# A change to a kernel

A Trainium2 kernel in raw Bass. Each change is traced through the code before it is run; then its result is given, and at the end why.

## The inputs

From the reference program:

~~~python
kernel_name = 'mk_flamingo_gated_d2_seqx_r8_f6c735'
~~~

The reference program's inputs, by name, type and shape:

~~~text
x: float32 [32, 64, 256]
ctx_512: float32 [32, 64, 64]
g_xattn: float32 [2]
g_ffn: float32 [2]
L0_xattn_q_norm_w: float32 [256]
L0_xattn_k_norm_w: float32 [64]
L0_xattn_w_out: float32 [256, 256]
L0_ffn_router_scale: float32 [256]
L0_ffn_gate_w: float32 [256, 8]
L0_ffn_gate_up: float32 [8, 256, 512]
L0_ffn_down: float32 [8, 256, 256]
L0_ffn_per_expert_scale: float32 [8]
L1_xattn_Wq: float32 [2048, 256]
L1_xattn_w_kc_q: float32 [16, 128, 192]
L1_xattn_w_kc_kv: float32 [16, 128, 64]
L1_xattn_W_qr: float32 [16, 192, 64]
L1_xattn_W_kr: float32 [16, 64, 64]
L1_xattn_Wo: float32 [256, 2048]
L1_ffn_gate_w: float32 [256, 768]
L1_ffn_up_w: float32 [256, 768]
L1_ffn_down_w: float32 [768, 256]
L1_ffn_gate_scale: float32 [768]
L1_ffn_up_scale: float32 [768]
L1_ffn_down_scale: float32 [256]
~~~

## The kernel

This version passes the check below. Parts that the changes do not touch are left out, as marked.

~~~python
import concourse.bass as bass
from concourse import mybir
from contextlib import ExitStack
FP32 = mybir.dt.float32
F32R = mybir.dt.float32r
BF16 = mybir.dt.bfloat16
I32 = mybir.dt.int32
U32 = mybir.dt.uint32
ALU = mybir.AluOpType
ACT = mybir.ActivationFunctionType
AX = mybir.AxisListType
B, S, C, DCTX = 32, 64, 256, 64
P = 128
NT = B * S // P
NBLK, TPB = NT // 4, 4
BT = TPB * P
CT = C // P
H, HD, KVH = 16, 16, 4
NE, ED = 8, 256
KD, DCQ, R = 128, 192, 64
# ... lines 21 to 66 left out
def stack_kernel(nc, a, out):
    top = ExitStack()
    def scope(stack, phase=""):
        def sb(name, shape, dt=FP32):
            return stack.enter_context(nc.sbuf_tensor(phase + name, shape, dt))
# ... lines 72 to 76 left out
    with top:
        sb, _, _ = scope(top)
        g = {
# ... lines 80 to 82 left out
            "mhi": sb("m_hi", [P, CT, H * DCTX], F32R),
            "mlo": sb("m_lo", [P, CT, H * DCTX], F32R),
            "pm": sb("p_out", [P, H // 2, C]),
# ... lines 86 to 123 left out
def setup_phase(nc, a, g, sb, pb, sem):
# ... lines 125 to 147 left out
    with nc.Block() as block:
# ... lines 149 to 192 left out
        def _(dve):
# ... lines 194 to 202 left out
            for w, nh, cw, sw in ((qw, H, g["cqw"], g["sqw"]), (kw, KVH, ckw, skw)):
# ... lines 204 to 245 left out
def attn0_phase(nc, a, g, sb, pb, sem):
    ident = g["const"][:, C_ID:C_ID + P]
    VW = HD + 1
    HH = H // 2
# ... lines 250 to 255 left out
    kbd = sb("k_blockdiag", [P, 4, 4, S])
    pr_ = sb("probs", [P, H, S])
    pT = sb("probsT", [P, H // 2, P])
    vbd = sb("v_blockdiag", [P, 2, KVH, 2 * VW])
    on = sb("heads_out", [P, H, HD])
    oT = sb("heads_outT", [P, 2, P])
    mx = sb("score_max", [P, H])
    rec = sb("sum_recip", [P, H])
    stage = sb("moe_stage", [P, 1536])
    ps_s = pb("ps_scores", [P, 2, 512])
    ps_pT = pb("ps_probsT", [P, H // 2, P])
# ... lines 267 to 270 left out
    pso = ps_o[:, 0:H * VW]
# ... lines 272 to 274 left out
    s_sh, s_pr, s_pT, s_pTe = sem("scores_shifted"), sem("probs_ready"), sem("probs_transposed"), sem("probsT_in_sbuf")
# ... lines 276 to 278 left out
    with nc.Block() as block:
# ... lines 280 to 293 left out
        def _(pool):
# ... lines 295 to 300 left out
            def repeat_k(t, first=False):
                if not first:
# ... lines 303 to 305 left out
            def values(t, first=False):
                if not first:
# ... lines 308 to 317 left out
            repeat_k(0, first=True)
# ... lines 319 to 321 left out
            def step(t, first=False):
                repeat_k(t + 2)
                rotate(t + 2)
                values(t, first)
            step(0, first=True)
# ... lines 327 to 336 left out
        def _(dve):
# ... lines 338 to 342 left out
            def rope_sum(t, first=False):
                dve.wait_ge(s_qc, t + 1)
                dve.wait_ge(s_rot, 2 * (t + 1))
                if not first:
                    dve.wait_ge(s_qkT, t)
                nc.vector.tensor_tensor(qr[:], qc[:], qs[:], ALU.add).then_inc(s_qr, 1)
            def shift(t, j):
                n = 2 * t + j + 1
                if not isinstance(n, int):
                    n = dve.snap(n)
                dve.wait_ge(s_sc, n)
                hs = slice(HH * j, HH * (j + 1))
                sv = ps_s[:, j].rearrange("p (h k) -> p h k", k=S)
                nc.vector.tensor_reduce(mx[:, hs], sv, AX.X, ALU.max).then_inc(s_mx, 1)
                dve.wait_ge(s_mx, n)
                nc.vector.tensor_tensor(pr_[:, hs], sv, bc(mx[:, hs], 2, S), ALU.subtract).then_inc(s_sh, 1)
# ... lines 359 to 371 left out
            rope_sum(0, first=True)
            rope_norm(1)
            rope_sum(1)
            shift(0, 0)
            shift(0, 1)
            def step(t, first=False, rope=True, scores=True):
                if rope:
                    rope_norm(t + 2)
                if scores:
                    shift(t + 1, 0)
                if rope:
                    rope_sum(t + 2)
                if scores:
                    shift(t + 1, 1)
                if not first:
                    residual(t - 1)
                finish(t)
            step(0, first=True)
# ... lines 390 to 392 left out
            step(NT - 1, rope=False, scores=False)
            residual(NT - 1)
        @block.scalar
        def _(act):
# ... lines 397 to 404 left out
            def exps(t, j):
                act.wait_ge(s_sh, 2 * t + j + 1)
                hs = slice(HH * j, HH * (j + 1))
                nc.scalar.activation(pr_[:, hs], pr_[:, hs], ACT.Exp, scale=float(HD) ** -0.5).then_inc(s_pr, 1)
            def probsT(t):
                act.wait_ge(s_pT, t + 1)
                nc.scalar.activation(pT[:], ps_pT[:], ACT.Copy).then_inc(s_pTe, 1)
# ... lines 412 to 417 left out
            def step(t, first=False, scores=True, keys=True):
                probsT(t)
                if not first:
                    headsT(t - 1)
                if scores:
                    exps(t + 1, 0)
                    exps(t + 1, 1)
# ... lines 425 to 427 left out
            exps(0, 0)
            exps(0, 1)
            qk(1)
            step(0, first=True)
# ... lines 432 to 439 left out
            step(15, scores=False, keys=False)
            headsT(15)
        @block.tensor
        def _(pe):
# ... lines 444 to 452 left out
            def scores(t):
                pe.wait_ge(s_qkE, t + 1)
                for g2 in range(2):
                    nc.tensor.matmul(ps_s[:, g2], g["identb"][:], g["maskb"][:], start=True, stop=False,
                                     skip_group_check=True)
                    for b2 in range(2):
                        for ct in range(2):
                            o = ct * 256
                            last = nc.tensor.matmul(ps_s[64 * b2:64 * b2 + 64, g2, o:o + 256],
                                                    qT[64 * g2:64 * g2 + 64, ct, 64 * b2:64 * b2 + 64],
                                                    kbd[64 * g2:64 * g2 + 64, 2 * ct + b2],
                                                    start=False, stop=True, skip_group_check=True)
                    last.then_inc(s_sc, 1)
            def probsT(t):
                pe.wait_ge(s_pr, 2 * t + 2)
                for q in range(H // 2):
                    last = nc.tensor.transpose(ps_pT[:, q], pr_[:, 2 * q:2 * q + 2].rearrange("p h k -> p (h k)"), ident)
                last.then_inc(s_pT, 1)
            def heads(t):
                pe.wait_ge(s_pTe, t + 1)
                pe.wait_ge(s_vb, t + 1)
                for b2 in range(2):
                    for q in range(H // 2):
# ... lines 476 to 486 left out
            def project(t):
                pe.wait_ge(s_oTe, t + 1)
                for c in range(2):
                    last = nc.tensor.matmul(ps_y[:, 0:C], oT[:, c], g["woutT"][:, c], start=(c == 0), stop=(c == 1))
                last.then_inc(s_y, 1)
            def step(t, first=False, next_scores=True, keys=True):
                probsT(t)
                if not first:
                    headsT(t - 1)
                if next_scores:
                    scores(t + 1)
                if not first:
                    project(t - 1)
# ... lines 500 to 504 left out
            scores(0)
            qkT(1)
            step(0, first=True)
# ... lines 508 to 512 left out
            project(NT - 1)
def moe_phase(nc, a, g, sb, pb, sem):
# ... lines 515 to 559 left out
    with nc.Block() as block:
# ... lines 561 to 580 left out
        def _(dve):
# ... lines 582 to 586 left out
            def low(k):
                dve.wait_ge(s_yh, k + 1)
                nc.vector.tensor_tensor(ylo[:], ps_t[:], yhi[:].bitcast(FP32), ALU.subtract).then_inc(s_yl, 1)
            def shift(k):
                link = Link(dve, s_rt, k * STEPS)
                r2 = bc(g["r2"][:, bass.ds(TPB * k, TPB)], 2, NE)
                dve.wait_ge(s_lg, k + 1)
                lv = ps_t[:, 0, 0:TPB * 2 * NE].rearrange("p (u j e) -> p j u e", j=2, e=NE)
                link(nc.vector.tensor_tensor(c1[:], lv[:, 0], r2, ALU.mult))
                link(nc.vector.tensor_tensor(lg[:], lv[:, 1], r2, ALU.mult))
                link(nc.vector.tensor_tensor(lg[:], lg[:], c1[:], ALU.add))
                link(nc.vector.tensor_reduce(m4[:], lg[:], AX.X, ALU.max))
                nc.vector.tensor_tensor(lg[:], lg[:], bc(m4[:], 2, NE), ALU.subtract).then_inc(s_rx, 1)
# ... lines 600 to 666 left out
            def block_(k, last=False):
                for e in range(NE - 1):
                    act_(k, e + 1, 0)
                    act_(k, e + 1, 1)
                    if e == NE - 2 and not last:
                        low(k + 1)
# ... lines 673 to 678 left out
                else:
                    shift(k + 1)
# ... lines 681 to 689 left out
            low(0)
            act_(0, 0, 0)
            act_(0, 0, 1)
            shift(0)
# ... lines 694 to 699 left out
        def _(act):
            def high(k):
                act.wait_ge(s_yt, k + 1)
                nc.scalar.activation(yhi[:], ps_t[:], ACT.Copy).then_inc(s_yh, 1)
# ... lines 704 to 728 left out
            def block_(k, last=False):
# ... lines 730 to 732 left out
                if not last:
                    high(k + 1)
                    router(k + 1)
                    act_(k + 1, 0)
            high(0)
# ... lines 738 to 743 left out
        def _(pe):
            whi, wlo = g["whi"], g["wlo"]
            def yT(k):
                for u in range(TPB):
                    pe.wait_ge(s_yn, TPB * k + (u + 1))
                    for c in range(CT):
                        last = nc.tensor.transpose(ps_t[:, c, u * P:(u + 1) * P], y[:, u, c * P:(c + 1) * P], ident)
                last.then_inc(s_yt, 1)
# ... lines 752 to 760 left out
            def up(k, e, first=False):
                for f in range(2):
                    if not first:
                        pe.wait_ge(s_ac, 2 * NE * k + 2 * (e - 1) + (f + 1))
                    for ps, o in ((ps_g[f], f * P), (ps_u[f], ED + f * P)):
                        for j, (w, yy) in enumerate(split_passes((whi, yhi), (wlo, ylo))):
                            for c in range(CT):
                                last = nc.tensor.matmul(ps[:], w[:, e, c * 512 + o:c * 512 + o + P], yy[:, c],
                                                        start=(j + c == 0), stop=(j == 2 and c == 1))
                    last.then_inc(s_gu, 1)
            def down(k, e, first=False):
                pe.wait_ge(s_al, 2 * NE * k + 2 * (e + 1))
                for u in range(TPB):
                    if not first and u % 2 == 0:
                        pe.wait_ge(s_mix, TPB * NE * k + TPB * (e - 1) + (u + 2))
                    for j, (w, aa) in enumerate(split_passes((whi, ahi), (wlo, alo))):
                        for f in range(2):
                            last = nc.tensor.matmul(ps_d[:, u], aa[:, e % 2, f, u * P:(u + 1) * P],
                                                    w[:, e, 1024 + f * C:1024 + (f + 1) * C],
                                                    start=(j + f == 0), stop=(j == 2 and f == 1))
                    if u % 2:
                        last.then_inc(s_dn, 1)
            def products(k, e):
                heads = [(h, h // 2, h % 2) for h in range(GH)]
                if e == 0:
                    pe.wait_ge(s_wl, 16 * LOADS * (k + 1))
                    pe.wait_ge(s_rt, STEPS * k + 2)
                    for t in range(2):
                        for h in range(GH):
                            last = nc.tensor.transpose(ps_t[0:96, t, h * KD:(h + 1) * KD],
                                                       wkcq[:, h, 96 * t:96 * t + 96], ident)
                elif e == 1:
                    pe.wait_ge(s_me, ME * k + 1)
                    for h, pr, h2 in heads:
                        for t in range(2):
                            nc.tensor.matmul(ps_t[64 * h2:64 * h2 + 64, 0, pr * KD:(pr + 1) * KD],
                                                    wqr[:, t, h], kcqT[:, t, h], start=(t == 0), stop=(t == 1))
                    for pr in range(2):
                        last = nc.tensor.transpose(ps_t[:, 1, pr * DCTX:(pr + 1) * DCTX],
                                                   wkr[:, 2 * pr:2 * pr + 2, :].rearrange("p h r -> p (h r)"),
                                                   ident[0:DCTX, 0:DCTX])
                elif e == 2:
                    pe.wait_ge(s_me, ME * k + 3)
                    for h in range(GH):
                        for ot in range(2):
                            o = (h % 2) * C + ot * P
                            last = nc.tensor.transpose(ps_t[:, h // 2, o:o + P], wo[:, ot, h * KD:(h + 1) * KD], ident)
                elif e == 3:
                    pe.wait_ge(s_me, ME * k + 4)
                    for h, pr, h2 in sorted(heads, key=lambda v: v[2]):
                        last = nc.tensor.matmul(ps_t[:, h2, pr * DCTX:(pr + 1) * DCTX], a1T[64 * h2:64 * h2 + 64, pr],
                                                krT[64 * h2:64 * h2 + 64, pr], start=True, stop=True)
                elif e == 4:
                    pe.wait_ge(s_me, ME * k + 5)
                    for h, pr, h2 in heads:
                        nc.tensor.matmul(ps_t[64 * h2:64 * h2 + 64, 1, pr * C:(pr + 1) * C], wkv[:, h], woT[:, h],
                                         start=True, stop=True)
                    for ct in range(CT):
                        for h, pr, h2 in heads:
                            o = (ct * GH + h) * DCTX
                            last = nc.tensor.matmul(ps_t[:, 0, o:o + DCTX], wq[:, h, ct * P:(ct + 1) * P], a2[:, h2, pr],
                                                    start=True, stop=True)
                else:
                    return
                last.then_inc(s_mt, 1)
            def block_(k, first=False, last=False):
                for e in range(NE):
                    if e + 1 < NE:
                        up(k, e + 1)
                        products(k, e)
                    elif not last:
                        logits(k + 1)
                        up(k + 1, 0)
                    if e == NE - 2 and not last:
                        pe.wait_ge(s_me, ME * (k + 1))
                        yT(k + 1)
                    down(k, e, first and e == 0)
            yT(0)
            pe.wait_ge(s_yl, 1)
            up(0, 0, first=True)
            logits(0)
            block_(0, first=True)
            with pe.Fori(1, NBLK - 1) as k:
                block_(k)
            block_(NBLK - 1, last=True)
def attn1_phase(nc, a, g, sb, pb, sem):
    ident = g["const"][:, C_ID:C_ID + P]
    NP = H // 2
    HH = H // 2
    y = sb("y", [P, TPB, C])
    yhi = sb("yT_hi", [P, CT, BT], F32R)
    ylo = sb("yT_lo", [P, CT, BT], F32R)
# ... lines 853 to 859 stand in the diff
    clo = sb("ctxT_lo", [P, 2, NP, 2, S], F32R)
    pmhi = sb("p_out_hi", [P, NP, C], F32R)
    pmlo = sb("p_out_lo", [P, NP, C], F32R)
    mx = sb("score_max", [P, H])
    sm = sb("prob_sum", [P, H])
    rec = sb("sum_recip", [P, H])
    raw = sb("ffn_raw", [P, 3 * 1536])
    QN = 3 * 1536 // NBLK
    p2 = sb("power_of_two", [P, QN])
    rnd = sb("rounded", [P, QN])
    ps_s = pb("ps_scores", [P, 2, 512])
    ps_pT = pb("ps_probsT", [P, NP, P])
    ps_c = pb("ps_ctxT", [P, 2, 512])
    ps_y = pb("ps_y", [P, 512])
    ps_k = pb("ps_kvT", [P, 512])
    s_v, s_raw, s_q8 = sem("dve_step"), sem("raw_loaded"), sem("fp8_step")
    s_yn, s_yt, s_yh, s_yl = sem("y_normed"), sem("y_transposed"), sem("y_hi"), sem("y_lo")
    s_q, s_qe = sem("q_ready"), sem("q_in_sbuf")
    s_kb, s_kT, s_kTe = sem("kv_ready"), sem("kv_transposed"), sem("kvT_in_sbuf")
    s_sc, s_mx, s_sh, s_ex, s_sum, s_rec, s_pr = (sem("scores_ready"), sem("max_ready"), sem("scores_shifted"),
                                                  sem("exp_ready"), sem("sum_ready"), sem("recip_ready"), sem("probs_ready"))
    s_pT, s_pTe, s_c, s_y = (sem("probs_transposed"), sem("probsT_in_sbuf"), sem("ctx_ready"),
                             sem("y_ready"))
    s_x, s_yf = sem("x_updated"), sem("y_bank_free")
    s_ch, s_cl, s_ph, s_pl = sem("ctx_hi"), sem("ctx_lo"), sem("p_out_hi"), sem("p_out_lo")
    QSTEPS = 6
    with nc.Block() as block:
        @block.sync
        def _(sp):
            for j, (name, t) in enumerate((("L1_ffn_gate_w", 2), ("L1_ffn_up_w", 2), ("L1_ffn_down_w", 6))):
                dst = raw[:, j * 1536:(j + 1) * 1536].rearrange("p (t n) -> p t n", t=t)
                sp.dma_start(dst, a[name].rearrange("(t p) n -> p t n", p=P)).then_inc(s_raw, 16)
        @block.gpsimd
        def _(pool):
            half = g["const"][:, C_HALF:C_HALF + 2]
            def keys(t, u, first=False):
                if not first:
                    pool.wait_ge(s_c, t - (TPB - 1))
                src = g["kvr"][:, bass.ds(2 * t, 2), :]
                nc.gpsimd.tensor_tensor(kvbd[u][:].rearrange("p b (h d) -> p b h d", h=2), bc(src, 2, 2),
                                        bc(bc(half, 1, 2), 3, DCTX), ALU.mult).then_inc(s_kb, 1)
            def low(t, u):
                pool.wait_ge(s_ch, t + 2)
                nc.gpsimd.tensor_tensor(clo[:, u % 2], cT[:], chi[:, u % 2].bitcast(FP32), ALU.subtract).then_inc(s_cl, 1)
            for u in range(TPB):
                keys(u, u, first=True)
            pool.wait_ge(s_ph, 1)
            nc.gpsimd.tensor_tensor(pmlo[:], g["pm"][:], pmhi[:].bitcast(FP32), ALU.subtract).then_inc(s_pl, 1)
            pool.sem_inc(s_cl, 1)
            with pool.Fori(0, NBLK - 1) as k:
                for u in range(TPB):
                    low(TPB * k + u, u)
                    keys(TPB * k + (u + TPB), u)
            for u in range(TPB):
                low(NT - TPB + u, u)
        @block.vector
        def _(dve):
            def const_or_snap(n):
                return n if isinstance(n, int) else dve.snap(n)
            def normed(k):
                for u in range(TPB):
                    t = TPB * k + u
                    nc.vector.tensor_scalar(y[:, u], g["x"][:, t, :], g["mean"][:, bass.ds(t, 1)], g["r"][:, 0, bass.ds(t, 1)],
                                            ALU.subtract, ALU.mult).then_inc(s_yn, 1)
            def low(k):
                dve.wait_ge(s_yh, k + 1)
                nc.vector.tensor_tensor(ylo[:], ps_c[:], yhi[:].bitcast(FP32), ALU.subtract).then_inc(s_yl, 1)
            def ffn_weights(k):
                link = Link(dve, s_q8, k * QSTEPS)
                w = raw[:, bass.ds(k * QN, QN)]
                link(nc.vector.tensor_scalar(p2[:].bitcast(I32), w.bitcast(I32), 0x7F800000, None, ALU.bitwise_and))
                link(nc.vector.tensor_scalar(p2[:], p2[:], 2.0 ** -6, 1.5 * 2.0 ** 20, ALU.max, ALU.mult))
                link(nc.vector.tensor_tensor(rnd[:], w, p2[:], ALU.add))
                link(nc.vector.tensor_tensor(rnd[:], rnd[:], p2[:], ALU.subtract))
# ... lines 934 to 940 stand in the diff
                dve.wait_ge(s_sc, n)
# ... lines 942 to 948 stand in the diff
                nc.vector.tensor_reduce(sm[:, hs], z[:, hs], AX.X, ALU.add).then_inc(s_sum, 1)
                dve.wait_ge(s_sum, n)
                nc.vector.reciprocal(rec[:, hs], sm[:, hs]).then_inc(s_rec, 1)
                dve.wait_ge(s_rec, n)
                nc.vector.tensor_tensor(z[:, hs], z[:, hs], bc(rec[:, hs], 2, S), ALU.mult).then_inc(s_pr, 1)
            def residual(t):
                n = const_or_snap(t + 1)
                dve.wait_ge(s_y, n)
                nc.vector.scalar_tensor_tensor(g["x"][:, t, :], ps_y[:, 0:C], g["tg"][:, 1:2], g["x"][:, t, :],
                                               ALU.mult, ALU.add).then_inc(s_x, 1)
                dve.wait_ge(s_x, n)
                nc.vector.bn_stats(g["bn"][:, t, :], g["x"][:, t, :]).then_inc(s_yf, 1)
# ... lines 961 to 974 stand in the diff
                        normed(k + 1)
            dve.sem_inc(s_yf, 1)
            ln_rstd(nc, g, Link(dve, s_v))
            normed(0)
# ... lines 979 to 987 stand in the diff
            block_(NBLK - 1, last=True)
            residual(NT - 1)
        @block.scalar
        def _(act):
# ... lines 992 to 999 stand in the diff
                act.wait_ge(s_kT, t + 1)
                nc.scalar.activation(kvbT[:], ps_k[:, 0:2 * P], ACT.Copy).then_inc(s_kTe, 1)
# ... lines 1002 to 1008 stand in the diff
            def ctxT(t, u):
                act.wait_ge(s_c, t + 1)
                act.wait_ge(s_cl, t + 1)
                src = ps_c[:].rearrange("p b (q s) -> p b q s", q=NP)
                nc.scalar.activation(cT[:].rearrange("p q b s -> p b q s"), src, ACT.Copy)
                nc.scalar.activation(chi[:, u % 2].rearrange("p q b s -> p b q s"), src, ACT.Copy).then_inc(s_ch, 1)
# ... lines 1015 to 1041 stand in the diff
        @block.tensor
        def _(pe):
            def yT(k):
                for u in range(TPB):
                    pe.wait_ge(s_yn, TPB * k + (u + 1))
# ... lines 1047 to 1054 stand in the diff
                        for c in range(CT):
                            last = nc.tensor.matmul(ps_c[:, p % 2], w[:, c, p * P:(p + 1) * P], yy[:, c],
                                                    start=(j + c == 0), stop=(j == 2 and c == 1))
                    last.then_inc(s_q, 1)
            def kvT(t, u):
                pe.wait_ge(s_kb, t + 1)
# ... lines 1061 to 1074 stand in the diff
                last.then_inc(s_pT, 1)
            def ctxT(t, u):
                pe.wait_ge(s_kb, t + 1)
                pe.wait_ge(s_pTe, t + 1)
                for b2 in range(2):
                    last = nc.tensor.matmul(ps_c[:, b2], kvbd[u][:, b2], pT[:, :, 64 * b2:64 * b2 + 64],
                                            start=True, stop=True)
                last.then_inc(s_c, 1)
            def project(t, u):
                pe.wait_ge(s_cl, t + 2)
                pe.wait_ge(s_yf, t + 1)
                for j, (cc, w) in enumerate(split_passes((chi, pmhi), (clo, pmlo))):
                    for p in range(NP):
                        last = nc.tensor.matmul(ps_y[:, 0:C], cc[:, u % 2, p].rearrange("p b s -> p (b s)"), w[:, p],
                                                start=(j + p == 0), stop=(j == 2 and p == NP - 1))
                last.then_inc(s_y, 1)
# ... lines 1091 to 1125 stand in the diff
            with pe.Fori(1, NBLK - 1) as k:
                block_(k)
            block_(NBLK - 1, last=True)
            project(NT - 1, TPB - 1)
def ffn_phase(nc, a, g, out, sb, pb, sem):
    ident = g["const"][:, C_ID:C_ID + P]
    wg, wu, wd = (g["wq8"][:, j * 1536:(j + 1) * 1536] for j in range(3))
    y = sb("y", [P, TPB, C])
    yhi = sb("yT_hi", [P, CT, BT], F32R)
    ylo = sb("yT_lo", [P, CT, BT], F32R)
    sg = sb("silu", [P, 2, BT])
    ac = sb("act", [P, 2, BT])
    ahi = sb("act_hi", [P, FT, BT], F32R)
    alo = sb("act_lo", [P, FT, BT], F32R)
    ot = sb("scaled", [P, TPB, C])
    ps_g = [pb(f"ps_gate{f}", [P, BT]) for f in range(2)]
    ps_u = [pb(f"ps_up{f}", [P, BT]) for f in range(2)]
    ps_t = pb("ps_yT", [P, CT, BT])
    ps_d = pb("ps_down", [P, TPB, C])
    s_v = sem("dve_step")
    s_yn, s_yt, s_yh, s_yl = sem("y_normed"), sem("y_transposed"), sem("y_hi"), sem("y_lo")
    s_gu, s_sg, s_ac, s_ah, s_al = sem("gate_up_ready"), sem("silu_ready"), sem("act_ready"), sem("act_hi"), sem("act_lo")
    s_dn, s_sc, s_x, s_out = sem("down_ready"), sem("scaled"), sem("x_final"), sem("stored")
    with nc.Block() as block:
        @block.sync
        def _(sp):
            ov = out.rearrange("(t b) s c -> t (b s) c", b=2)
            with sp.Fori(0, NT) as t:
                sp.wait_ge(s_x, t + 1)
                sp.dma_start(ov[bass.ds(t, 1)].rearrange("t p c -> (t p) c"), g["x"][:, t, :]).then_inc(s_out, 16)
            sp.wait_ge(s_out, 16 * NT)
        @block.vector
        def _(dve):
            def normed(k):
                for u in range(TPB):
                    t = TPB * k + u
                    nc.vector.tensor_scalar(y[:, u], g["x"][:, t, :], g["mean"][:, bass.ds(t, 1)], g["r"][:, 0, bass.ds(t, 1)],
                                            ALU.subtract, ALU.mult).then_inc(s_yn, 1)
            def low(k):
                dve.wait_ge(s_yh, k + 1)
                nc.vector.tensor_tensor(ylo[:], ps_t[:], yhi[:].bitcast(FP32), ALU.subtract).then_inc(s_yl, 1)
            def block_(k, last=False):
                for f in range(FT):
                    m = FT * k + (f + 1)
                    dve.wait_ge(s_sg, m)
                    nc.vector.scalar_tensor_tensor(ac[:, f % 2], ps_u[f % 2][:], g["fus"][:, f:f + 1], sg[:, f % 2],
                                                   ALU.mult, ALU.mult).then_inc(s_ac, 1)
                    dve.wait_ge(s_ah, m)
                    nc.vector.tensor_tensor(alo[:, f], ac[:, f % 2], ahi[:, f].bitcast(FP32), ALU.subtract).then_inc(s_al, 1)
                    if f == 2 and not last:
                        normed(k + 1)
                if not last:
                    low(k + 1)
                for u in range(TPB):
                    t = TPB * k + u
                    if u % 2 == 0:
                        dve.wait_ge(s_dn, 2 * k + (u // 2 + 1))
                    nc.vector.tensor_tensor(ot[:, u], ps_d[:, u], g["dsg"][:], ALU.mult).then_inc(s_sc, 1)
                for u in range(TPB):
                    t = TPB * k + u
                    dve.wait_ge(s_sc, TPB * k + (u + 1))
                    nc.vector.tensor_tensor(g["x"][:, t, :], g["x"][:, t, :], ot[:, u], ALU.add).then_inc(s_x, 1)
            ln_rstd(nc, g, Link(dve, s_v))
            normed(0)
            low(0)
            with dve.Fori(0, NBLK - 1) as k:
                block_(k)
            block_(NBLK - 1, last=True)
        @block.scalar
        def _(act):
            def high(k):
                act.wait_ge(s_yt, k + 1)
                nc.scalar.activation(yhi[:], ps_t[:], ACT.Copy).then_inc(s_yh, 1)
            def block_(k, last=False):
                for f in range(FT):
                    m = FT * k + (f + 1)
                    act.wait_ge(s_gu, m)
                    nc.scalar.activation(sg[:, f % 2], ps_g[f % 2][:], ACT.Silu, scale=g["fgs"][:, f:f + 1]).then_inc(s_sg, 1)
                    act.wait_ge(s_ac, m)
                    nc.scalar.activation(ahi[:, f], ac[:, f % 2], ACT.Copy).then_inc(s_ah, 1)
                if not last:
                    high(k + 1)
            high(0)
# ... lines 1209 to 1212 left out
        def _(pe):
            def yT(k):
                for u in range(TPB):
                    pe.wait_ge(s_yn, TPB * k + (u + 1))
                    for c in range(CT):
                        last = nc.tensor.transpose(ps_t[:, c, u * P:(u + 1) * P], y[:, u, c * P:(c + 1) * P], ident)
                last.then_inc(s_yt, 1)
            def block_(k, last=False):
                for f in range(FT):
# ... lines 1222 to 1225 left out
                    for ps, w in ((ps_g[f % 2], wg), (ps_u[f % 2], wu)):
                        for j, yy in enumerate((yhi, ylo)):
                            for c in range(CT):
                                last_ = nc.tensor.matmul(ps[:], w[:, c * FI + f * P:c * FI + (f + 1) * P], yy[:, c],
                                                         start=(j + c == 0), stop=(j + c == 2))
                    last_.then_inc(s_gu, 1)
                if not last:
                    yT(k + 1)
# ... lines 1234 to 1241 left out
            yT(0)
# ... lines 1243 to 1250 left out
def constants():
# ... lines 1252 to 1255 left out
    causal = np.arange(S)[None, :] > (p % S)[:, None]
    c[:, C_MASK:C_MASK + 512] = np.tile(np.where(causal, np.float32(-1e30), np.float32(0)), (1, 8))
    c[p, C_NSEL + (p // HD) % 4] = 1
    c[p, C_HALF + p // S] = 1
    pos = np.arange(S, dtype=np.float32)
# ... lines 1261 to 1270 left out
def kernel(**inputs):
# ... lines 1272 to 1281 left out
    out = nc.dram_tensor("out_0_dram", (B, S, C), FP32, kind="ExternalOutput").ap()
# ... lines 1283 to 1285 left out
~~~

## The check

Each version is built for the chip and then run in the instruction-level simulator with its race detector on. The run must end, and the outputs must be finite and agree with the reference within bounds. A version can fail by a data race, a semaphore race, a deadlock, NaN or inf, wrong values, a read of memory that it has not written, or a refusal by the build. The simulator fills memory that was never written with NaN and refuses most reads of bytes that still belong to an earlier tile.

## Change 1, to the kernel above

~~~diff
--- before.py
+++ after.py
@@ -853,7 +853,7 @@
     qt = sb("q_tilT", [P, NP, BT])
     kvbd = [sb(f"kv_blockdiag{u}", [P, 2, P]) for u in range(TPB)]
     kvbT = sb("kv_blockdiagT", [P, 2, P])
-    z = sb("probs", [P, H, S])
+    z2 = sb("probs", [P, 2, H, S])
     pT = sb("probsT", [P, NP, P])
     cT = sb("ctxT", [P, NP, 2, S])
     chi = sb("ctxT_hi", [P, 2, NP, 2, S], F32R)
@@ -934,7 +934,8 @@
                 link(nc.vector.tensor_scalar(p2[:], rnd[:], OVERFLOW, 0.0, ALU.mult, ALU.mult))
                 link(nc.vector.tensor_tensor(g["wq8"][:, bass.ds(k * QN, QN)], rnd[:], p2[:], ALU.add))
                 assert link.n == QSTEPS
-            def shift(t, j):
+            def shift(t, u, j):
+                z = z2[:, u % 2]
                 n = const_or_snap(2 * t + (j + 1))
                 hs = slice(HH * j, HH * (j + 1))
                 sv = ps_s[:, j].rearrange("p (h k) -> p h k", k=S)
@@ -942,7 +943,8 @@
                 nc.vector.tensor_reduce(mx[:, hs], sv, AX.X, ALU.max).then_inc(s_mx, 1)
                 dve.wait_ge(s_mx, n)
                 nc.vector.tensor_tensor(z[:, hs], sv, bc(mx[:, hs], 2, S), ALU.subtract).then_inc(s_sh, 1)
-            def normalise(t, j):
+            def normalise(t, u, j):
+                z = z2[:, u % 2]
                 n = const_or_snap(2 * t + (j + 1))
                 hs = slice(HH * j, HH * (j + 1))
                 dve.wait_ge(s_ex, n)
@@ -961,14 +963,15 @@
             def block_(k, first=False, last=False):
                 for u in range(TPB):
                     t = TPB * k + u
-                    if u == 2 and not last:
-                        low(k + 1)
-                    if u == 3 and not last:
+                    if u == TPB - 1 and not last:
                         ffn_weights(k + 1)
                     if not (last and u == TPB - 1):
-                        for j in range(2):
-                            shift(t + 1, j)
-                            normalise(t + 1, j)
+                        shift(t + 1, u + 1, 0)
+                        shift(t + 1, u + 1, 1)
+                        if u == 2 and not last:
+                            low(k + 1)
+                        normalise(t + 1, u + 1, 0)
+                        normalise(t + 1, u + 1, 1)
                     if not (first and u == 0):
                         residual(t - 1)
                     if u == 1 and not last:
@@ -979,9 +982,10 @@
             low(0)
             dve.wait_ge(s_raw, 48)
             ffn_weights(0)
-            for j in range(2):
-                shift(0, j)
-                normalise(0, j)
+            shift(0, 0, 0)
+            shift(0, 0, 1)
+            normalise(0, 0, 0)
+            normalise(0, 0, 1)
             block_(0, first=True)
             with dve.Fori(1, NBLK - 1) as k:
                 block_(k)
@@ -992,8 +996,8 @@
             def high(k):
                 act.wait_ge(s_yt, k + 1)
                 nc.scalar.activation(yhi[:], ps_c[:], ACT.Copy).then_inc(s_yh, 1)
-            def queries(k):
-                for p in range(NP):
+            def queries(k, ps):
+                for p in ps:
                     act.wait_ge(s_q, NP * k + (p + 1))
                     nc.scalar.activation(qt[:, p], ps_c[:, p % 2], ACT.Copy).then_inc(s_qe, 1)
             def kvT(t):
@@ -1002,7 +1006,8 @@
             def probsT(t):
                 act.wait_ge(s_pT, t + 1)
                 nc.scalar.activation(pT[:], ps_pT[:], ACT.Copy).then_inc(s_pTe, 1)
-            def exps(t, j):
+            def exps(t, u, j):
+                z = z2[:, u % 2]
                 act.wait_ge(s_sh, 2 * t + (j + 1))
                 hs = slice(HH * j, HH * (j + 1))
                 nc.scalar.activation(z[:, hs], z[:, hs], ACT.Exp).then_inc(s_ex, 1)
@@ -1015,27 +1020,31 @@
             def block_(k, last=False):
                 for u in range(TPB):
                     t = TPB * k + u
-                    more = not (last and u == TPB - 1)
-                    probsT(t)
-                    if u == 2 and not last:
-                        high(k + 1)
-                    if u == 3 and not last:
-                        queries(k + 1)
-                    if more:
-                        exps(t + 1, 0)
+                    if u == TPB - 1:
+                        probsT(t)
+                        if not last:
+                            queries(k + 1, range(NP - 1))
+                            exps(t + 1, u + 1, 0)
+                            queries(k + 1, range(NP - 1, NP))
+                            kvT(t + 2)
+                            exps(t + 1, u + 1, 1)
+                    else:
+                        if not (last and u >= 2):
+                            kvT(t + 2)
+                        exps(t + 1, u + 1, 0)
+                        if u == 2 and not last:
+                            high(k + 1)
+                        probsT(t)
+                        exps(t + 1, u + 1, 1)
                     ctxT(t, u)
-                    if not (last and u >= 2):
-                        kvT(t + 2)
-                    if more:
-                        exps(t + 1, 1)
             act.sem_inc(s_ch, 1)
             high(0)
             nc.scalar.activation(pmhi[:], g["pm"][:], ACT.Copy).then_inc(s_ph, 1)
-            queries(0)
+            queries(0, range(NP))
             kvT(0)
-            exps(0, 0)
-            exps(0, 1)
+            exps(0, 0, 0)
             kvT(1)
+            exps(0, 0, 1)
             with act.Fori(0, NBLK - 1) as k:
                 block_(k)
             block_(NBLK - 1, last=True)
@@ -1047,8 +1056,8 @@
                     for c in range(CT):
                         last = nc.tensor.transpose(ps_c[:, c, u * P:(u + 1) * P], y[:, u, c * P:(c + 1) * P], ident)
                 last.then_inc(s_yt, 1)
-            def queries(k):
-                for p in range(NP):
+            def queries(k, ps):
+                for p in ps:
                     if p >= 2:
                         pe.wait_ge(s_qe, NP * k + (p - 1))
                     for j, (w, yy) in enumerate(split_passes((g["mhi"], yhi), (g["mlo"], ylo))):
@@ -1061,14 +1070,18 @@
                 for b2 in range(2):
                     last = nc.tensor.transpose(ps_k[:, b2 * P:(b2 + 1) * P], kvbd[u][:, b2], ident)
                 last.then_inc(s_kT, 1)
-            def scores(u, j):
+            def scores(t, u, j, first=False):
+                pe.wait_ge(s_kTe, t + 1)
+                if not first:
+                    pe.wait_ge(s_sh, 2 * (t - 1) + (j + 1))
                 for p in range(4 * j, 4 * j + 4):
                     for b2 in range(2):
                         c = u * P + 64 * b2
                         last = nc.tensor.matmul(ps_s[64 * b2:64 * b2 + 64, j, (p % 4) * P:(p % 4 + 1) * P],
                                                 qt[:, p, c:c + 64], kvbT[:, b2], start=True, stop=True)
                 last.then_inc(s_sc, 1)
-            def probsT(t):
+            def probsT(t, u):
+                z = z2[:, u % 2]
                 pe.wait_ge(s_pr, 2 * t + 2)
                 for p in range(NP):
                     last = nc.tensor.transpose(ps_pT[:, p], z[:, 2 * p:2 * p + 2].rearrange("p h k -> p (h k)"), ident)
@@ -1091,35 +1104,38 @@
             def block_(k, first=False, last=False):
                 for u in range(TPB):
                     t = TPB * k + u
-                    more = not (last and u == TPB - 1)
-                    un = (u + 1) % TPB
-                    probsT(t)
-                    pe.wait_ge(s_ch, t + 1)
-                    if u == 2 and not last:
-                        yT(k + 1)
-                    if u == 3 and not last:
-                        queries(k + 1)
-                        pe.wait_ge(s_qe, NP * (k + 2))
-                    if more:
-                        pe.wait_ge(s_kTe, t + 2)
-                        scores(un, 0)
+                    if u < TPB - 1:
+                        scores(t + 1, u + 1, 0)
+                        scores(t + 1, u + 1, 1)
+                        if not (last and u == 2):
+                            kvT(t + 2, (u + 2) % TPB)
+                        pe.wait_ge(s_ch, t + 1)
+                        if u == 2 and not last:
+                            yT(k + 1)
+                        probsT(t, u)
+                    if not (first and u == 0):
+                        project(t - 1, u - 1)
+                    if u == TPB - 1:
+                        probsT(t, u)
+                        pe.wait_ge(s_ch, t + 1)
+                        if not last:
+                            queries(k + 1, range(5))
+                            pe.wait_ge(s_qe, NP * (k + 1) + 4)
+                            scores(t + 1, 0, 0)
+                            queries(k + 1, range(5, NP))
+                            pe.wait_ge(s_qe, NP * (k + 2))
+                            scores(t + 1, 0, 1)
+                            kvT(t + 2, 1)
                     if u == 2 and not last:
                         pe.wait_ge(s_yl, k + 2)
                     ctxT(t, u)
-                    if more:
-                        scores(un, 1)
-                    if not (last and u >= 2):
-                        kvT(t + 2, (u + 2) % TPB)
-                    if not (first and u == 0):
-                        project(t - 1, u - 1)
             yT(0)
             pe.wait_ge(s_yl, 1)
-            queries(0)
+            queries(0, range(NP))
             kvT(0, 0)
-            pe.wait_ge(s_kTe, 1)
             pe.wait_ge(s_qe, NP)
-            scores(0, 0)
-            scores(0, 1)
+            scores(0, 0, 0, first=True)
+            scores(0, 0, 1, first=True)
             kvT(1, 1)
             pe.wait_ge(s_pl, 1)
             block_(0, first=True)
~~~

### Trace

**1. Hunks in order.**
- `z` [P,H,S] becomes `z2` [P,2,H,S], SBUF.
- DVE `shift` and `normalise` take `u` and pick `z2[:, u % 2]`.
- DVE block order: both shifts, `low` at u=2 between shift and normalise, then both normalises, then residual. `ffn_weights` stays at u=3, before the shifts. The prologue follows the same order.
- ACT `queries` takes a range, `exps` takes `u`, and the block and prologue are reordered.
- PE `queries` takes a range. `scores` gains waits on `s_kTe` and `s_sh`. `probsT` takes `u`. In the block, scores come first, project moves before ctxT, and u=3 interleaves queries and scores on `ps_c` and `ps_s`.

**2. Space and operands.** `z2` adds 16·64·4 = 4096 bytes per partition. The printed attn1 tiles come to about 110.6 KB after the change, the largest being raw 18,432 and qt 16,384. The resident tiles are partly left out, so no total can be formed. PSUM is unchanged at 2+2+2+1+1 = 8 banks. The slice `z2[:, u%2]` is a [P,H,S] view, so every consumer has its old shape. No engine gains a new kind of operand.

**3. Parity of z2.** Calls for t+1 pass u+1. At u=3 that is 4, slot 0, and tile 4(k+1) is then read by `probsT(t, 0)` in slot 0. At t=0 shift, exps, normalise and probsT all use slot 0. Tile 15 is written with u+1=3, slot 1, and read with u=3. Names and slots agree on all trips.

**4. Is slot reuse ordered?** shift(t+1) overwrites the slot that PE probsT(t-1) read. It waits `dve.wait_ge(s_sc, n)` with n=2(t+1)+j+1, raised by scores(t+1,j). PE issues that score in iteration t, after probsT(t-1) in iteration t-1, and the Trainium skill (TensorE page) says MATMULs complete in program order. For t=1, shift(2,0) waits s_sc≥5, and probsT(0) precedes scores(2). ACT's exps(t-1) finished before normalise(t-1) through s_ex. Closed by the s_sc wait.

**5. ps_s reuse.** scores(t+1,j) may now run before probsT(t), so s_pr no longer guards the bank. The new line `pe.wait_ge(s_sh, 2 * (t - 1) + (j + 1))` for tile t+1 gives 2t+j+1, which is the increment on shift(t,j)'s subtract, the last reader of bank j. Tile 1, j=0 waits 1, and j=1 waits 2. The reduce finished before it through s_mx. PE on bank 1 while DVE reads bank 0 is no collision. Only DVE increments s_sh, so no other increment can meet the wait.

**6. ps_k and kvbT.** PE kvT(t+2) rewrites ps_k. scores(t+1) before it waited s_kTe≥t+2, so ACT's copy of kvT(t+1) is over. ACT kvT(t+2) rewrites kvbT after s_kT≥t+3, raised after both scores(t+1) on PE. In the prologue, PE does kvT(0), scores(0,0), scores(0,1), kvT(1), and ACT waits s_kT≥2 for its second copy. At the end, PE omits kvT at last u=2 (tile 16), and ACT omits it for u≥2. The counts match at 16 each.

**7. ps_c.** At u<3 PE waits `s_ch >= t+1`. With the seed of 1 that means ACT ctxT(t-1) has read. At u=2 yT(k+1) then fills both banks, ACT high and DVE low read them in turn (low waits s_yh), and `pe.wait_ge(s_yl, k + 2)` precedes ctxT(t). At u=3 the s_ch wait precedes queries. Query p waits s_qe≥8(k+1)+p-1, so its own bank's earlier result is out. With k=0: p=2 waits 9, p=4 waits 11, then the wait for 12 lets scores(4,0,0) read qt[0..3]. Query 5 waits 12, query 7 waits 14, then 16 precedes scores(4,0,1) and ctxT(3). All eight reads precede the overwrite.

**8. qt overwrite.** ACT writes qt[:,p] of block k+1 after s_q. The last old reader is scores(4k+3), issued by PE in iteration u=2, ahead of the queries. y and yhi reuse is similar: high waits s_yt, and PE's old queries came earlier. ylo follows s_yh.

**9. ps_pT and pT.** PE probsT(t) writes ps_pT after ctxT(t-1), which waited s_pTe≥t. ACT probsT(t) writes pT after s_pT≥t+1, hence after ctxT(t-1) on PE. Both hold with the new order.

**10. Context pieces.** project(t-1) now comes before ctxT(t). It waits s_cl≥t+1; seed 1 plus low(0..t-1) gives t+1. Pool low(t-1) needs s_ch≥t+1, already given by ACT ctxT(t-1), so ctxT(t) is not needed. chi slot u%2 is overwritten by ACT ctxT(t) after s_c≥t+1, which follows project(t-1) and so project(t-2). At u=0, u-1=-1 gives slot 1, right for tile 4k-1. project waits s_yf≥t, met by the seed and residual(t-2).

**11. Does any engine cycle exist at u=2?** Take t=2. PE scores(3) need s_kTe≥4 (ACT kvT(3), iteration 1) and s_sh 5 and 6 (DVE iteration 1). PE kvT(4) needs s_kb≥5, from pool keys(4) after low(0) and s_c≥1. yT(1) needs normed(1), done on DVE at u=1 after residual(0), whose project(0) is in PE iteration 1. ACT does kvT(4), exps(3,0), then high. DVE does shift(3,0), shift(3,1), then low on s_yh. ACT probsT(2) needs PE probsT(2), which needs s_pr≥6 from DVE iteration 1. ACT exps(3,1) follows, then normalise(3,1). No cycle.

**12. Is u=3 a cycle?** Take t=3. PE does project(2) (residual(1), DVE iteration 2), then probsT(3) on s_pr≥8 from iteration 2, whose exps(3,1) is in ACT iteration 2. ACT probsT(3), then queries 0..6. PE queries 0..4, scores(4,0), then 5..7 with s_qe waits at most 14, all in ACT's first range. ACT exps(4,0) needs s_sh≥9, from DVE shift(4,0) on scores(4,0), already issued. ACT query 7 brings s_qe to 16, PE does scores(4,1) and kvT(5), ACT kvT(5) and exps(4,1), and DVE shift(4,1) waits only on scores(4,1). It closes without a cycle. On the last block PE and ACT both skip this branch and run probsT(15), ctxT(15).

**13. DVE neighbours.** Two shifts in a row use different `hs` slices of mx, and each subtract waits s_mx. normalise keeps its s_ex, s_sum and s_rec waits. Each function still makes one snap per call, so the register load is as before. `low` between shift and normalise touches only ylo, yhi and ps_c.

**14. Weighing.** No failing access was found. The riskiest is the early scores(t+1,j) into ps_s, closed by the new s_sh wait. Next is scores(t+1,0,0) in the middle of the queries, closed by `NP * (k + 1) + 4`. What is left is the unseen resident SBUF total, where 4 KiB should fit. The forecast is a pass.

Verdict before the run: it passes the check (chance of passing: 93 in 100).

### Result

The version passed the check.

## Why change 1 passed

A near version failed with a data race:

~~~text
RaceCondition: Single-core race (core 0)
WRITE(attn1_q_tilT) without proper synchronization with prior op READ(attn1_q_tilT) which is PE instruction #2761, but this WRITE is only synchronized with PE instructions through #2748.
Prior Instruction I-4749 :  PE Matmult out=[dt.float32@attn1_ps_scores_set+384:[[1024, 64], [1, 128]]] in=[dt.float32@attn1_kv_blockdiagT_set:[[256, 128], [1, 128]], dt.float32@attn1_q_tilT_set+1536:[[4096, 128], [1, 64]]] start_tensor_calc=True stop_tensor_calc=True tile_size=(128, 64) tile_position=(0, 0) 
[cut]
~~~

From that version to this one:

~~~diff
--- before.py
+++ after.py
@@ -1121,4 +1121,5 @@
                         if not last:
                             queries(k + 1, range(5))
+                            pe.wait_ge(s_qe, NP * (k + 1) + 4)
                             scores(t + 1, 0, 0)
                             queries(k + 1, range(5, NP))
~~~

The easiest place to break is block boundary u = 3, where `scores(t + 1, 0, 0)` reads `qt[:, 0]` to `qt[:, 3]` of the new block between PE's queries. Inside `queries(k + 1, range(5))` the last wait is at p = 4: `NP * k + (p - 1)`, which is 8(k+1)+3. It proves only copies 0 to 2. The line `pe.wait_ge(s_qe, NP * (k + 1) + 4)` proves copy 3. ACT's copies 0 to 3 wait only for queries 0 to 3, which PE issues before this wait, so the wait can be met.

The near version lacks exactly that line. Its message names PE reading `q_tilT_set+1536`, which is 3·512: p = 3, u = 0, b2 = 0. The output at `ps_scores_set+384` agrees. ACT's copy of query 3 follows that query's last matmul, likely #2748. Six matmuls of query 4, six for score pairs 0 to 2 and one more give #2761. Nothing then made the read follow the copy, so it could take the previous block's queries.

The rule comes from code and message: a consumer on another engine must wait for a count that proves the last piece it reads. The remaining pieces wait for 8(k+2) before `scores(t + 1, 0, 1)`. Early writes to `ps_s` are held by the new `s_sh` wait.

On a chip. No chip run of this version is shown, and a pass in the simulator leaves that open.

The trace in hindsight. The forecast was right. Step 7 decided it: for k = 0 the waits are 9, 10, 11, then 12 before the first score half, and at last 16 before the second.
Step 2, "about 110.6 KB": the printed attn1 tiles sum to 110,784 bytes. Step 12, "waits only on scores(4,1)": `shift` also has `dve.wait_ge(s_mx, n)`, met by its own reduce. Step 13, "one snap per call": integer arguments take none.
Step 2 had no resident total and step 13's register load was assumed; the passing build settles both. The six matmuls per query rest on `split_passes`, whose body is left out. The pass also bears out the no-cycle findings of steps 11 and 12 in the simulator.

To carry over. When a consumer is moved between the pieces of a producer loop, compute which pieces the last executed wait proves complete and compare that with the highest piece the consumer reads; a bank-reuse wait inside the loop may lag by one or more pieces.
